# A change to a kernel

A Trainium2 kernel in raw Bass. Each change is traced through the code before it is run; then its result is given, and at the end why.

## The inputs

From the reference program:

~~~python
kernel_name = 'mk_macaron_d1_jaxref_r8_652b7c'
~~~

The reference program's inputs, by name, type and shape:

~~~text
L0_attn_x: float32 [2, 512, 512]
L0_attn_Wq: float32 [4096, 512]
L0_attn_Wk: float32 [1024, 512]
L0_attn_Wv: float32 [1024, 512]
L0_attn_Wo: float32 [512, 4096]
L0_attn_q_norm_w: float32 [128]
L0_attn_k_norm_w: float32 [128]
L0_ffn_gate_w: float32 [1792, 512]
L0_ffn_gate_su: float32 [1792, 4]
L0_ffn_gate_sv: float32 [4, 512]
L0_ffn_up_w: float32 [1792, 512]
L0_ffn_up_su: float32 [1792, 4]
L0_ffn_up_sv: float32 [4, 512]
L0_ffn_down_w: float32 [512, 1792]
L0_ffn_down_su: float32 [512, 4]
L0_ffn_down_sv: float32 [4, 1792]
~~~

## The kernel

This version passes the check below. Parts that the changes do not touch are left out, as marked.

~~~python
import itertools
from collections import namedtuple
from contextlib import ExitStack
import numpy as np
import concourse.bass as bass
from concourse import mybir
F32, F32R, I32 = mybir.dt.float32, mybir.dt.float32r, mybir.dt.int32
ALU = mybir.AluOpType
ACT = mybir.ActivationFunctionType
AX = mybir.AxisListType
P = 128
BANKS = 8
B, S, DM = 2, 512, 512
KC = DM // P
TB = S // P
H, HKV, HD = 32, 8, 128
G = H // HKV
QKVW = (G + 2) * HD
HALF = QKVW // 2
FI = 1792
R = 4
CH = 2
STACK = 2 * 4 * R
# ... lines 24 to 32 left out
COLS = dict(gu0=2 * DM, gu1=2 * DM, down=CH * DM)
START = dict(gu0=0, gu1=2 * DM, down=4 * DM)
# ... lines 35 to 40 left out
PLAIN = (0, STEPS - 1), (0,)
A = ("a11", "a12", "a21", "a22")
MIXES = ("t1", "t2", "t3", "t4")
GATED = ((0, 0), (1, 1), (1, 0), (0, 1))
# ... lines 45 to 50 stand in the diff
FIRST_PAIRED = SEVEN_FROM * B * TB
SEVEN_QKV = {1: ("a11", "b11"), 2: ("a12", "b21"), 6: ("s2", "t2"), 5: ("s1", "t1"), 7: ("s3", "t3"), 4: ("a22", "t4"),
             3: ("s4", "b22")}
QKV_ROOMS = 7
# ... lines 55 to 61 stand in the diff
    with ExitStack() as ctx:
        def sb(name, shape, dt=F32, stack=ctx):
            return stack.enter_context(nc.sbuf_tensor(name, [P, *shape], dt))
        def semaphore(name):
            return ctx.enter_context(nc.semaphore(name))
        full = [semaphore(f"full{i}") for i in range(BANKS)]
        evac = [semaphore(f"evac{i}") for i in range(BANKS)]
        banks = [ctx.enter_context(nc.psum_tensor(f"bank{i}", [P, 512], F32)) for i in range(BANKS)]
        x_in = [semaphore(f"x_in{t}") for t in range(B * TB)]
        fix_in, norm_in, x_out = semaphore("fix_in"), semaphore("norm_in"), semaphore("x_out")
        w_in = {k: semaphore(f"w_in_{k}") for k in (*KINDS, "qkv", "o")}
        x_kept = semaphore("x_kept")
        ring_in, ring_out = ([semaphore(f"ring_{n}{i}") for i in range(2)] for n in ("in", "out"))
        w_out = {k: semaphore(f"w_out_{k}") for k in KINDS}
        fac_in = {k: semaphore(f"fac_in_{k}") for k in KINDS}
        fix_hi, fac_hi, ffn_hi, qkv_hi, o_hi = (semaphore(f"{n}_hi") for n in ("fix", "fac", "ffn", "qkv", "o"))
        xn_hi, d_hi_done, kT_hi_done, qT_hi_done, probT_hi_done, oT_hi_done = (
            semaphore(f"{n}_hi_done") for n in ("xn", "d", "kT", "qT", "probT", "oT"))
        token_sums_hi = semaphore("token_sums_hi")
        rows_copied, v_hi_done, exp_done, prob_done = (semaphore(n) for n in ("rows_copied", "v_hi_done", "exp_done", "prob_done"))
        prob_shared = semaphore("prob_shared")
        fix_lo, fac_lo, ffn_lo, qkv_lo, o_lo = (semaphore(f"{n}_lo") for n in ("fix", "fac", "ffn", "qkv", "o"))
        xn_pool_done = semaphore("xn_pool_done")
        whole_pair_done, token_sums_done, token_sums_lo, qkv_mixed, v_lo_done = (
            semaphore(n) for n in ("whole_pair_done", "token_sums_done", "token_sums_lo", "qkv_mixed", "v_lo_done"))
# ... lines 87 to 92 stand in the diff
            semaphore(n) for n in ("xn_done", "d_done", "sums_done", "root_done", "ln_root_done", "inverse_done", "own"))
        xr, token_sums = [], []
        for u in range(PAIRS):
            with ExitStack() as before:
# ... lines 97 to 103 left out
            sum_h = sb(f"sum_h{u}", [4, 2 * P], F32R)
            with ExitStack() as before:
                sum_f = sb(f"sum{u}", [4, 2 * P], F32, before)
            token_sums.append((sum_f, sum_h, sb(f"sum_l{u}", [4, 2 * P], F32R)))
        xnT_hi, xnT_lo = sb("xnT_hi", [KC, B * S], F32R), sb("xnT_lo", [KC, B * S], F32R)
        xn = sb("xn", [TB, DM])
        ident = sb("ident", [P])
        norm_ws, w_product, q_scale = sb("norm_ws", [2]), sb("w_product", [1]), sb("q_scale", [HKV])
        stats, mv = sb("stats", [B * TB, 6]), sb("mv", [B * TB, 2])
        ROOTS = 2 * (G + 1)
        row_roots = tuple(sb(f"row_root_{n}", [ROOTS]) for n in "myab")
        ln_roots = tuple(sb(f"ln_root_{n}", [TB]) for n in "myab")
        row_root, ln_root = row_roots[1][:, :].rearrange("p (u h) -> p u h", u=2), ln_roots[1]
        bias = sb("bias", [G, S])
        fac, fix = {k: t[0:STACK, :] for k, t in fac_all.items()}, fix_all[0:STACK, :]
# ... lines 119 to 143 left out
        with ExitStack() as last:
            d_hi_1, d_lo_1 = sb("d_hi1", [CH, B, S], F32R, last), sb("d_lo1", [CH, B, S], F32R, last)
            silu_1, d_1 = sb("silu1", [CH, S], F32, last), sb("d1", [CH, S], F32, last)
            sb("rows_end", [3 * 2 * 2 * HALF + 2 * (G + 1) * HD + LEAD * (G + 2) * HD - 2 * CH * B * S - 2 * CH * S], F32, last)
            mix_1, more_1 = mix_room(1, last), more_room(1, last)
        gated = [gated_0, (silu_1, d_1, d_hi_1, d_lo_1)]
        mixes, more = [mix_0, mix_1], [more_0, more_1]
        ahead_h, ahead_l = sb("ahead_h", [3, 2 * HALF], F32R), sb("ahead_l", [3, 2 * HALF], F32R)
        square = sb("square", [2, G + 1, HD])
        rows = sb("rows", [LEAD, G + 2, HD])
        o_h, o_l = sb("o_h", [G, DM], F32R), sb("o_l", [G, DM], F32R)
        v_h, v_l = sb("v_h", [B, TB, HD], F32R), sb("v_l", [B, TB, HD], F32R)
        kT = sb("kT", [2, S], F32R)
        kT_h, kT_l = kT[:, 0, :], kT[:, 1, :]
        qT_h, qT_l = sb("qT_h", [G, P], F32R), sb("qT_l", [G, P], F32R)
        prob = sb("prob", [G, S])
# ... lines 160 to 165 stand in the diff
        room = [early_room, late_room]
        qkv_raw = {name: late_room[0][:, n * 2 * HALF:(n + 1) * 2 * HALF] for n, name in enumerate(("b11", "b12", "b21", "b22"))}
        o_raw = late_room[0][:, 0:G * DM].rearrange("p (k c) -> p k c", k=G)
# ... lines 169 to 173 left out
        def unit(n):
            g, bi = divmod(n, B * TB)
            return g, *divmod(bi, TB)
        def seven(p, s):
            return s not in PLAIN[p]
        def gate_nth(p, s, c, b):
            return (p * STEPS + s) * CH * B + (GATED.index((c, b)) if seven(p, s) else b * CH + c)
# ... lines 181 to 201 left out
        def place(p, block):
            raw, h, l = room[p]
            mixed, mixed_h, mixed_l, _ = more[p]
# ... lines 205 to 222 left out
        QKV_SPLITS = [(g, block) for g in range(HKV) for block in QKV_BLOCKS[g]]
# ... lines 224 to 226 left out
        QKV_MIXES = [(g, block) for g in range(SEVEN_FROM, HKV) for block in ("t1", "t2", "t3", "t4")]
        def qkv_nth(g, block):
            return QKV_SPLITS.index((g, block))
# ... lines 230 to 232 left out
        def in_halves(n):
            return unit(n)[2] == 0 and 0 < n < UNITS - LEAD
        def paired(n):
            return FIRST_PAIRED <= n < UNITS
        def last_with(g, block):
# ... lines 238 to 240 left out
            m = next(m for m, (_, b) in SEVEN_QKV.items() if b == block)
            return results["seven", last - 1, m]
        def probT_nth(n, j):
            turns = sum(unit(u)[2] + 1 for u in range(n))
# ... lines 245 to 250 stand in the diff
            return G // 2 if n in SHARED else G
        results = {}
        def tensor_program():
            made, taken, rotation = [0] * BANKS, [0] * BANKS, [range(BANKS)]
            def result(*key, bank=None):
# ... lines 256 to 262 left out
                return r, banks[r.bank]
# ... lines 264 to 268 left out
            def scale_weights(s, kind):
                pe.wait_ge(fac_lo, SCALES.index((s, kind)) + 1)
                if s == 0:
                    pe.wait_ge(fix_lo, 2 if kind == "down" else 1)
                for half in range(2):
                    r, bank = result("scale", s, kind, half)
# ... lines 275 to 283 left out
            def turn_normed(L, b, blocks=range(TB)):
                for t in blocks:
                    if (L, b, t) in XN_POOL:
                        pe.wait_ge(xn_pool_done, XN_POOL.index((L, b, t)) + 1)
                    else:
                        pe.wait_ge(xn_done, XN_DVE.index((L, b, t)) + 1)
# ... lines 290 to 293 left out
            def gate_up(p, s, c, b, halves=(0, 1)):
                _, w_h, w_l = room[p]
# ... lines 296 to 307 left out
            def first_gate_up(p):
                _, w_h, w_l = room[p]
# ... lines 310 to 332 left out
            def last_down(p, s, b, t):
                _, w_h, w_l = room[p]
                _, _, d_hi, d_lo = gated[p]
# ... lines 336 to 346 left out
            def down(p, s, b, blocks=range(TB)):
                _, w_h, w_l = room[p]
                _, _, d_hi, d_lo = gated[p]
# ... lines 350 to 369 left out
            def product(p, s, m):
                block, tokens, sum_in = SEVEN[m]
                _, w_h, w_l = place(p, block)
# ... lines 373 to 472 left out
            def product_qkv(n, m):
# ... lines 474 to 488 left out
                for k in range(2):
                    w = slice(k * HALF, (k + 1) * HALF)
                    last = matmul3(bank[:, 0:HALF], tokens[k], (w_h[:, w], w_l[:, w]), k == 0 and m in (1, 2, 5), k == 1, True)
                last.then_inc(full[r.bank], 1)
            def turn_rows(n):
                pe.wait_ge(rows_normed, n + 1)
                r, bank = result("turn_q", n)
                for h in range(G):
                    last = pe.transpose(bank[:, h * P:(h + 1) * P], rows[:, n % LEAD, h, :], ident[:, :])
                last.then_inc(full[r.bank], 1)
                r, bank = result("turn_k", n)
                pe.transpose(bank[:, 0:P], rows[:, n % LEAD, G, :], ident[:, :]).then_inc(full[r.bank], 1)
            def scores_by_parts(n):
                keys = (unit(n)[2] + 1) * P
                turned_q, turned_k = results["turn_q", n], results["turn_k", n]
                pe.wait_ge(qT_hi_done, n + 1)
                pe.wait_ge(evac[turned_k.bank], turned_k.nth)
                for heads in ((0, 1), (2, 3)):
                    made_now = [result("scores", n, h) for h in heads]
                    for h, (_, bank) in zip(heads, made_now):
                        pe.matmul(bank[:, 0:keys], qT_h[:, h, :], kT_h[:, 0:keys], start=True, stop=False)
                        pe.matmul(bank[:, 0:keys], qT_h[:, h, :], kT_l[:, 0:keys], start=False, stop=False)
                    if heads[0] == 0:
                        pe.wait_ge(evac[turned_q.bank], turned_q.nth)
                    for h, (r, bank) in zip(heads, made_now):
# ... lines 514 to 525 stand in the diff
                        for head in (h, h + 1):
                            cols = (head - h) * 2 * P
                            pe.matmul(bank[:, cols:cols + 2 * P], qT_h[:, head, :], kT[:, :, 0:P], start=True, stop=False,
                                      skip_group_check=True)
                            last = pe.matmul(bank[:, cols:cols + P], qT_l[:, head, :], kT_h[:, 0:P], start=False, stop=True,
# ... lines 531 to 533 left out
                for h in range(G):
                    r, bank = result("scores", n, h)
                    last = matmul3(bank[:, 0:keys], (qT_h[:, h, :], qT_l[:, h, :]), (kT_h[:, 0:keys], kT_l[:, 0:keys]), True, True)
                    last.then_inc(full[r.bank], 1)
            def turn_probabilities(n):
                for j in range(unit(n)[2] + 1):
# ... lines 540 to 547 left out
            def weigh_values(n):
                _, b, i = unit(n)
# ... lines 550 to 565 left out
            def project_out(n):
                g = unit(n)[0]
# ... lines 568 to 575 left out
            def slot(n):
                ahead = n + LEAD
                first, second = paired(ahead) and n % 2 == 0, paired(ahead) and n % 2 == 1
                if ahead == FIRST_PAIRED:
                    rotation[0] = range(1, BANKS)
                scores(n)
# ... lines 582 to 588 stand in the diff
                    return
                if n:
                    weigh_values(n - 1)
                if first:
                    product_qkv(ahead, 1)
                    product_qkv(ahead, 2)
                elif second:
                    product_qkv(ahead - 1, 5)
# ... lines 597 to 603 stand in the diff
                    project_out(n - 1)
                if first:
                    product_qkv(ahead, 6)
                elif second:
# ... lines 608 to 613 left out
            pe.wait_ge(ident_done, 2)
# ... lines 615 to 636 left out
        def scalar_program():
            def load_first():
                act.dma_start(lo_rows, factor_lo).then_inc(fix_in, 16)
                act.dma_start(fac_raw["gu0"], ffn_fac[0, 0]).then_inc(fac_in["gu0"], 16)
                act.dma_start(xr[TB - 1][:, :], x_rows[TB - 1]).then_inc(x_in[TB - 1], 16)
            def stack_factors(s, kind):
# ... lines 643 to 646 left out
                act.activation(fac[kind], fac_raw[kind], ACT.Copy, scale=LEFT if kind == "down" else RIGHT).then_inc(fac_hi, 1)
            def split(p, s, *blocks):
                for block in blocks:
                    raw, h, _ = place(p, block)
# ... lines 651 to 670 left out
                    act.copy(h, raw).then_inc(ffn_hi, 1)
            def turn_normed(L, b, blocks=range(TB)):
                for t in blocks:
                    r = results["xn", L, b, t]
                    cols = slice(b * S + t * P, b * S + (t + 1) * P)
# ... lines 676 to 679 left out
                    act.copy(xnT_hi[:, :, cols], turned).then_inc(xn_hi, 1)
# ... lines 681 to 683 left out
            def gate(p, s, c, b):
                silu, _, _, _ = gated[p]
                r = results["gate_up", p, s, c, b, 0]
                act.wait_ge(full[r.bank], r.nth)
                act.activation(silu[:, c, :], banks[r.bank][:, :], ACT.Silu).then_inc(evac[r.bank], 1)
            def gated_hi(p, s, c, b):
                _, d, d_hi, _ = gated[p]
                up = results["gate_up", p, s, c, b, 1]
                act.wait_ge(evac[up.bank], up.nth)
                act.copy(d_hi[:, c, b, :], d[:, c, :]).then_inc(d_hi_done, 1)
            def partial_sum(p, s, m, half):
                r = results["product", p, s, m, half]
                act.wait_ge(full[r.bank], r.nth)
                act.copy(more[p][3][:, (1, 6, 7).index(m), half, :], banks[r.bank][:, :]).then_inc(evac[r.bank], 1)
            def silu_of(p, s, c, b):
                silu, _, _, _ = gated[p]
# ... lines 700 to 708 left out
            def product_hi(p, s, c, b):
                _, d, d_hi, _ = gated[p]
# ... lines 711 to 819 left out
            def split_qkv(g, *blocks):
                for block in blocks:
                    if block[0] == "t":
                        act.wait_ge(qkv_mixed, QKV_MIXES.index((g, block)) + 1)
# ... lines 824 to 829 left out
                    act.copy(qkv_place(g, block)[0], qkv_raw[block]).then_inc(qkv_hi, 1)
            def token_sums_round(u):
                act.wait_ge(x_kept, 16 * B * TB)
                act.wait_ge(token_sums_done, 4 * (u + 1))
                act.copy(token_sums[u][1][:, :, :], token_sums[u][0][:, :, :]).then_inc(token_sums_hi, 1)
            def split_o(g, chunks):
# ... lines 836 to 839 left out
                for k in chunks:
                    act.copy(o_h[:, k, :], o_raw[:, k, :]).then_inc(o_hi, 1)
            def project_left(n):
                r = results["left", n]
                act.wait_ge(full[r.bank], r.nth)
                act.copy(rows[:, n % LEAD, 0:LEFT_HEADS, :],
                         banks[r.bank][:, 0:HALF].rearrange("p (h d) -> p h d", h=LEFT_HEADS)).then_inc(evac[r.bank], 1)
            def project_right(n):
                _, b, t = unit(n)
                r = results["right", n]
                act.wait_ge(full[r.bank], r.nth)
                keys_end = HALF - HD
                act.copy(rows[:, n % LEAD, LEFT_HEADS:G + 1, :],
                         banks[r.bank][:, 0:keys_end].rearrange("p (h d) -> p h d", h=G + 1 - LEFT_HEADS)).then_inc(rows_copied, 1)
                act.copy(v_h[:, b, t, :], banks[r.bank][:, keys_end:HALF]).then_inc(v_hi_done, 1)
            def take_sum(n, m):
                r = results["seven", n, m]
                act.wait_ge(full[r.bank], r.nth)
                heads = slice(0, LEFT_HEADS) if m == 1 else slice(LEFT_HEADS, G + 2)
                act.copy(rows[:, (n + (m == 7)) % LEAD, heads, :],
                         banks[r.bank][:, 0:HALF].rearrange("p (h d) -> p h d", h=LEFT_HEADS)).then_inc(evac[r.bank], 1)
            def take_left(n):
                r = results["seven", n, 4]
                act.wait_ge(full[r.bank], r.nth)
                act.copy(rows[:, (n + 1) % LEAD, 0:LEFT_HEADS, :],
                         banks[r.bank][:, 0:HALF].rearrange("p (h d) -> p h d", h=LEFT_HEADS)).then_inc(evac[r.bank], 1)
            def values_hi(n):
                for u, m in ((n, 3), (n + 1, 5)):
                    _, b, t = unit(u)
                    r = results["seven", n, m]
                    act.wait_ge(evac[r.bank], r.nth)
                    act.copy(v_h[:, b, t, :], rows[:, u % LEAD, G + 1, :]).then_inc(v_hi_done, 1)
            def turn_rows(n):
# ... lines 873 to 878 stand in the diff
                act.wait_ge(full[r.bank], r.nth)
                act.activation(qT_h[:, :, :], banks[r.bank][:, :].rearrange("p (h q) -> p h q", h=G), ACT.Copy,
                               scale=q_scale[:, g:g + 1]).then_inc(qT_hi_done, 1)
                if not keys_first(n):
                    turn_keys(n)
            def turn_keys(n):
                t = unit(n)[2]
                r = results["turn_k", n]
                act.wait_ge(full[r.bank], r.nth)
                act.copy(kT_h[:, t * P:(t + 1) * P], banks[r.bank][:, 0:P]).then_inc(kT_hi_done, 1)
            def exponentials(n, heads):
                keys = (unit(n)[2] + 1) * P
                for h in heads:
                    r = results["scores", n, h - h % 2 if in_halves(n) else h]
                    act.wait_ge(evac[r.bank], r.nth)
                    p = prob[:, h, 0:keys]
                    last = act.activation(p, p, ACT.Exp, bias=neg_top[:, h:h + 1], scale=-1.0, accum_out=total[:, h:h + 1])
                    if h == G - 1:
                        last.then_inc(exp_done, 1)
            def probabilities(n):
                keys = (unit(n)[2] + 1) * P
                act.wait_ge(inverse_done, n + 1)
                for h in range(own_heads(n)):
                    p = prob[:, h, 0:keys]
                    act.activation(p, p, ACT.Copy, scale=inverse[:, h:h + 1]).then_inc(prob_done, 1)
            def turn_probabilities(n, blocks=None):
                for j in blocks or range(unit(n)[2] + 1):
                    r = results["turn_prob", n, j]
                    act.wait_ge(full[r.bank], r.nth)
                    act.copy(probT_h[:, j, :, :], banks[r.bank][:, :].rearrange("p (h q) -> p h q", h=G)).then_inc(probT_hi_done, 1)
            def weigh_values(n):
                r = results["values", n]
                act.wait_ge(full[r.bank], r.nth)
                act.copy(oT_h[:, :, :], banks[r.bank][:, :].rearrange("p (h q) -> p h q", h=G)).then_inc(oT_hi_done, 1)
            def late_slot(n):
                exponentials(n, range(G))
                if n == UNITS - LEAD:
                    turn_rows(n + 1)
                probabilities(n)
                if UNITS - LEAD < n < UNITS - 1:
                    turn_rows(n + 1)
                weigh_values(n - 1)
                turn_probabilities(n)
                if n == UNITS - LEAD:
# ... lines 923 to 972 left out
            act.wait_ge(zeroed, 1 + NK)
            act.activation(fix[:, 0:DM], fix_raw[:, 0:DM], ACT.Copy, scale=LEFT).then_inc(fix_hi, 1)
            stack_factors(0, "gu0")
            act.activation(fix[:, DM:2 * DM], fix_raw[:, DM:2 * DM], ACT.Copy, scale=RIGHT).then_inc(fix_hi, 1)
# ... lines 977 to 998 left out
        def vector_program():
# ... lines 1000 to 1042 left out
            def scale_weights(s, kind):
                raw = early_room[0]
                dve.wait_ge(w_in[kind], 16 * (s + 1))
                for half in range(2):
                    r = results["scale", s, kind, half]
                    cols = slice(START[kind] + half * DM, START[kind] + (half + 1) * DM)
                    dve.wait_ge(full[r.bank], r.nth)
                    dve.tensor_tensor(raw[:, cols], banks[r.bank][:, :], raw[:, cols], ALU.mult).then_inc(evac[r.bank], 1)
            def turn_normed(L, b, blocks=range(TB)):
                for t in blocks:
                    r = results["xn", L, b, t]
                    cols = slice(b * S + t * P, b * S + (t + 1) * P)
# ... lines 1055 to 1060 left out
            def gated_up(p, s, c, b):
                silu, d, _, _ = gated[p]
# ... lines 1063 to 1066 left out
            def gated_lo(p, s, c, b):
                _, d, d_hi, d_lo = gated[p]
# ... lines 1069 to 1088 left out
            def add_up(p, s, c, b, half):
                silu, d, _, _ = gated[p]
# ... lines 1091 to 1100 left out
            def gated_product(p, s, c, b):
                silu, d, _, _ = gated[p]
# ... lines 1103 to 1114 left out
            def product_lo(p, s, c, b):
                _, d, d_hi, d_lo = gated[p]
# ... lines 1117 to 1123 left out
            def mix_tokens(p, *ats):
                b12, b22 = whole[:, 0:2, :], whole[:, 2:4, :]
                b11, t2, _, b21 = (mixed_tokens(p, at) for at in range(4))
# ... lines 1127 to 1136 left out
            def mix_lo(p, *ats):
                for at in ats:
                    t_h, t_l = (t[:, at, :, :] for t in mixes[p][:2])
                    if at < 2:
                        dve.wait_ge(mix_done, p * len(MIXES) + MIX_ORDER.index(2 * at + 1) + 1)
                    dve.wait_ge(mix_hi_done, p * len(MIXES) + at + 1)
                    dve.tensor_tensor(t_l, mixed_tokens(p, at), t_h.bitcast(F32), ALU.subtract).then_inc(mix_lo_done, 1)
# ... lines 1144 to 1222 left out
            def from_ffn_to_attention():
# ... lines 1224 to 1233 left out
                turn_normed(1, 1, (0, 1))
                sum_squares(0)
                sum_squares(1)
                pair_roots(0)
                values_lo(2)
                turn_normed(1, 1, (2, 3))
                dve.wait_ge(q_scale_done, 1 + HKV)
                dve.wait_ge(bias_done, 1 + 2 * G)
                turn_rows(0)
                sum_squares(2)
                values_lo(3)
            def values_lo(n):
                _, b, t = unit(n)
                r = results["right", n]
                dve.wait_ge(v_hi_done, n + 1)
                dve.tensor_tensor(v_l[:, b, t, :], banks[r.bank][:, HALF - HD:HALF], v_h[:, b, t, :].bitcast(F32),
                                  ALU.subtract).then_inc(evac[r.bank], 1)
            def sum_squares(n):
                dve.wait_ge(squares_done, n + 1)
                dve.tensor_reduce(sums[:, n % 2, :], square[:, n % 2, :, :], AX.X, ALU.add).then_inc(sums_done, 1)
            def pair_roots(n, at=None, other=None):
                dve.wait_ge(sums_done, n + 2)
                dve.wait_ge(rows_normed, n)
                for step, last in enumerate(inverse_root(row_roots, sums[:, :, :].rearrange("p u h -> p (u h)"), RMS_EPS,
                                                         slice(0, ROOTS), 1.0 / HD)):
                    if step == at:
                        other()
# ... lines 1261 to 1266 stand in the diff
                dve.wait_ge(qT_hi_done, n + 1)
                dve.scalar_tensor_tensor(qT_l[:, :, :], banks[r.bank][:, :].rearrange("p (h q) -> p h q", h=G), q_scale[:, g:g + 1],
                                         qT_h[:, :, :].bitcast(F32), ALU.mult, ALU.subtract).then_inc(evac[r.bank], 1)
                if not keys_first(n):
                    turn_keys(n)
            def turn_keys(n):
                t = unit(n)[2]
                r = results["turn_k", n]
# ... lines 1275 to 1280 stand in the diff
                if in_halves(n):
                    two = [results["scores", n, h] for h in range(0, G, 2)]
                    for h, r in zip(range(0, G, 2), two):
                        dve.wait_ge(full[r.bank], r.nth)
                        rests = banks[r.bank][:, :].rearrange("p (h m c) -> p h m c", h=2, m=2)[:, :, 1, :]
                        own_step(dve.tensor_tensor(prob[:, h:h + 2, 0:P], rests, bias[:, h:h + 2, S - P:S], ALU.add))
                    for h in range(G):
# ... lines 1288 to 1290 left out
                        last = dve.tensor_tensor_reduce(prob[:, h, 0:P], banks[r.bank][:, h % 2 * 2 * P:h % 2 * 2 * P + P],
# ... lines 1292 to 1295 left out
                for h in range(G):
                    r = results["scores", n, h]
                    dve.wait_ge(full[r.bank], r.nth)
                    dve.tensor_tensor_reduce(prob[:, h, 0:keys], banks[r.bank][:, 0:keys], bias[:, h, S - keys:S],
# ... lines 1300 to 1303 left out
            def probabilities(n):
                keys = (unit(n)[2] + 1) * P
                dve.wait_ge(inverse_done, n + 1)
                for h in range(own_heads(n), G):
                    p = prob[:, h, 0:keys]
                    dve.tensor_scalar(p, p, inverse[:, h:h + 1], None, ALU.mult).then_inc(prob_shared, 1)
            def turn_probabilities(n, blocks=None):
                for j in blocks or range(unit(n)[2] + 1):
                    r = results["turn_prob", n, j]
                    dve.wait_ge(probT_hi_done, probT_nth(n, j) + 1)
                    dve.tensor_tensor(probT_l[:, j, :, :], banks[r.bank][:, :].rearrange("p (h q) -> p h q", h=G),
                                      probT_h[:, j, :, :].bitcast(F32), ALU.subtract).then_inc(evac[r.bank], 1)
            def weigh_values(n):
                r = results["values", n]
                dve.wait_ge(oT_hi_done, n + 1)
                dve.tensor_tensor(oT_l[:, :, :], banks[r.bank][:, :].rearrange("p (h q) -> p h q", h=G), oT_h[:, :, :].bitcast(F32),
                                  ALU.subtract).then_inc(evac[r.bank], 1)
            def project_out(n):
# ... lines 1322 to 1326 left out
                dve.tensor_tensor(row if g < HKV - 1 else xr[b * TB + t][:, :], banks[r.bank][:, :], row, ALU.add).then_inc(evac[r.bank], 1)
# ... lines 1328 to 1335 left out
            def output_statistics(n):
                _, b, t = unit(n)
# ... lines 1338 to 1371 left out
            def slot(n):
# ... lines 1373 to 1393 left out
                turn_first = n in (0, FIRST_PAIRED - LEAD)
                if turn_first:
                    turn_rows(n + 1)
                if n % 2 == 0:
                    pair_roots(n + LEAD - 2)
                if paired(ahead):
                    add_products(ahead, 2) if n % 2 == 0 else add_products(ahead - 1, 5)
                if not turn_first:
                    turn_rows(n + 1)
# ... lines 1403 to 1408 left out
                if n == UNITS - 5:
                    output_statistics(UNITS - 6)
                if paired(ahead) and n % 2:
# ... lines 1412 to 1417 stand in the diff
            normal_roots(0, 0)
            normalize(0, 0)
            scale_weights(0, "gu0")
# ... lines 1421 to 1447 left out
        def pool_program():
            def rest(lo, raw, hi):
                return pool.tensor_tensor(lo, raw, hi.bitcast(F32), ALU.subtract)
            def stack_factors(s, kind):
                pool.wait_ge(fac_hi, SCALES.index((s, kind)) + 1)
# ... lines 1453 to 1458 left out
            def mix_weights(p, s, first=True, second=True):
# ... lines 1460 to 1472 left out
                if first:
                    pool.tensor_tensor(s1, a21, a22, ALU.add).then_inc(weights_mixed, 1)
                    pool.wait_ge(weights_mixed, before + 1)
                    pool.tensor_tensor(s2, s1, a11, ALU.subtract).then_inc(weights_mixed, 1)
                if second:
                    pool.tensor_tensor(s3, a11, a21, ALU.subtract).then_inc(weights_mixed, 1)
                    pool.wait_ge(weights_mixed, before + 2)
                    pool.tensor_tensor(s4, a12, s2, ALU.subtract).then_inc(weights_mixed, 1)
# ... lines 1481 to 1487 left out
            def normalize(L, b):
                pool.wait_ge(ln_root_done, LN_ORDER.index((L, b, 0)) + 1)
                pool.wait_ge(qkv_lo, len(QKV_SPLITS))
                for t in range(TB):
                    r = results["xn", L - 1, 1, t]
                    pool.wait_ge(full[r.bank], r.nth)
                    pool.tensor_scalar(xn[:, t, :], xr[b * TB + t][:, :], mv[:, b * TB + t, 0:1], ln_root[:, t:t + 1],
                                       ALU.subtract, ALU.mult).then_inc(xn_pool_done, 1)
# ... lines 1496 to 1500 left out
            def mix_qkv(g, *blocks):
                for block in blocks:
# ... lines 1503 to 1510 left out
                    else:
                        pool.wait_ge(qkv_mixed, QKV_MIXES.index((g, "t1")) + 1)
                    left, right = {"t1": ("b12", "b11"), "t2": ("b22", "t1"), "t3": ("b22", "b12"), "t4": ("b21", "t2")}[block]
                    pool.tensor_tensor(qkv_raw[block], qkv_raw[left], qkv_raw[right], ALU.subtract).then_inc(qkv_mixed, 1)
            def sum_tokens(u):
# ... lines 1516 to 1522 left out
                cols = slice(b * S + t * P, b * S + (t + 2) * P)
# ... lines 1524 to 1537 left out
            def values_lo(n):
                for u in (n, n + 1):
                    _, b, t = unit(u)
# ... lines 1541 to 1546 left out
            def square_rows(n):
# ... lines 1548 to 1555 left out
                pool.tensor_tensor(square[:, n % 2, :, :], row, row, ALU.mult).then_inc(squares_done, 1)
            def norm_rows(n):
# ... lines 1558 to 1560 left out
                pool.tensor_tensor(row, row, by, ALU.mult).then_inc(rows_normed, 1)
# ... lines 1562 to 1633 left out
            pool.memset(fix_all[:, :].bitcast(F32), 0.0).then_inc(zeroed, 1)
            for kind in KINDS:
                pool.memset(fac_all[kind][:, :].bitcast(F32), 0.0).then_inc(zeroed, 1)
            pool.memset(ident[:, :], 0.0).then_inc(ident_done, 1)
            pool.wait_ge(ident_done, 1)
            pool.affine_select(out=ident[:, :], in_=ident[:, :], compare_op=ALU.not_equal, fill=1.0,
                               base=0, pattern=[[-1, P]], channel_multiplier=1).then_inc(ident_done, 1)
# ... lines 1641 to 1646 left out
            rest(fix[:, DM:2 * DM], fix_raw[:, DM:2 * DM], fix[:, DM:2 * DM]).then_inc(fix_lo, 1)
            stack_factors(0, "down")
            split(0, 0, *A, "d0", "d1")
            ffn(0)
            split_qkv(0, *QKV_BLOCKS[0])
            pool.wait_ge(norm_in, 16)
            pool.tensor_tensor(w_product[:, :], norm_ws[:, 0:1], norm_ws[:, 1:2], ALU.mult).then_inc(q_scale_done, 1)
            pool.wait_ge(q_scale_done, 1)
            for g in range(HKV):
                pool.tensor_scalar(q_scale[:, g:g + 1], w_product[:, :], float(HD) ** -0.5 * 2.0 ** g, None,
                                   ALU.mult).then_inc(q_scale_done, 1)
            pool.iota(distance[:, :], pattern=[[1, S]], base=-(S - P), channel_multiplier=-1).then_inc(bias_done, 1)
            pool.wait_ge(bias_done, 1)
            pool.wait_ge(xn_done, XN_DVE.index((1, 0, TB - 1)) + 1)
            for h in range(G):
                pool.tensor_scalar(bias[:, h, :], distance[:, :], float(np.float32(SLOPE0 ** (h + 1))), None,
                                   ALU.mult).then_inc(bias_done, 1)
            pool.wait_ge(bias_done, 1 + G)
            for h in range(G):
                pool.affine_select(out=bias[:, h, :], in_=bias[:, h, :], compare_op=ALU.is_ge, fill=MASKED, base=S - P,
                                   pattern=[[-1, S]], channel_multiplier=1).then_inc(bias_done, 1)
# ... lines 1668 to 1676 left out
        def sync_program():
            def load_factors(s, kind):
                if s:
                    sp.wait_ge(fac_lo, SCALES.index((s - 1, kind)) + 1)
                sp.dma_start(fac_raw[kind], ffn_fac[s, KINDS.index(kind)]).then_inc(fac_in[kind], 16)
            def wait_for_room(p, s, kind):
                if kind == "gu0" and seven(p, s - 1):
                    sp.wait_ge(weights_mixed, 4 * sevens(p, s - 1))
                if kind != "gu0" or s - 1 <= 1:
                    sp.wait_ge(ffn_lo, split_nth(p, s - 1, {"gu0": "a12", "gu1": "a22", "down": "d1"}[kind]) + 1)
            def load_ffn(s, kind):
                if s:
                    wait_for_room(0, s, kind)
                    sp.wait_ge(w_out[kind], 16 * s)
                cols = slice(START[kind], START[kind] + COLS[kind])
                sp.dma_start(early_room[0][:, cols], ffn_w[s, :, cols]).then_inc(w_in[kind], 16)
            def keep_scaled(s, kind):
                r = results["scale", s, kind, 1]
                sp.wait_ge(evac[r.bank], r.nth)
                cols = slice(START[kind], START[kind] + COLS[kind])
                sp.dma_start(scaled[s, :, cols], early_room[0][:, cols]).then_inc(w_out[kind], 16)
            def load_scaled(s, kind):
                if s:
                    wait_for_room(1, s, kind)
                sp.wait_ge(w_out[kind], 16 * (s + 1))
                cols = slice(START[kind], START[kind] + COLS[kind])
                sp.dma_start(late_room[0][:, cols], scaled[s, :, cols]).then_inc(w_in[kind], 16)
            def load_qkv(g):
                if g:
                    sp.wait_ge(o_lo, g * G)
                else:
                    r = results["product", 0, STEPS - 2, 4, 1]
                    sp.wait_ge(full[r.bank], r.nth)
                sp.dma_start(late_room[0][:, :], w_qkv[g]).then_inc(w_in["qkv"], 16)
            def keep_rows(b):
                for t in range(TB):
                    r = results["down", 0, STEPS - 1, b, t]
                    sp.wait_ge(evac[r.bank], r.nth)
                    sp.dma_start(x_between[b * TB + t], xr[b * TB + t][:, :]).then_inc(x_kept, 16)
                if b == B - 1:
                    sp.wait_ge(x_kept, 16 * B * TB)
            def ring_store(n):
                g, b, t = unit(n)
                r = results["out", n]
                sp.wait_ge(evac[r.bank], r.nth)
                if g < HKV - 1:
                    sp.dma_start(x_between[b * TB + t], x_ring[:, n % 2, :]).then_inc(ring_out[n % 2], 16)
            def ring_load(n):
                g, b, t = unit(n)
# ... lines 1726 to 1731 stand in the diff
            sp.dma_start(fix_raw, ffn_fix).then_inc(fix_in, 16)
            for t in range(TB - 1):
                sp.dma_start(xr[t][:, :], x_rows[t]).then_inc(x_in[t], 16)
            for kind in KINDS[1:]:
                sp.dma_start(fac_raw[kind], ffn_fac[0, KINDS.index(kind)]).then_inc(fac_in[kind], 16)
            for t in range(TB):
                sp.wait_ge(x_in[t], 16)
# ... lines 1739 to 1741 left out
            for t in range(TB, B * TB):
                sp.dma_start(xr[t][:, :], x_rows[t]).then_inc(x_in[t], 16)
            sp.dma_start(norm_ws[:, :], norm_w).then_inc(norm_in, 16)
# ... lines 1745 to 1777 left out
            load_o(0)
            keep_rows(1)
            for n in range(2):
# ... lines 1781 to 1786 stand in the diff
                    else:
                        sp.wait_ge(o_lo, HKV * G)
                        for kind in KINDS:
                            load_scaled(0, kind)
                if at == 6 and g < HKV - 1:
# ... lines 1792 to 1800 left out
            for b in range(B):
                for t in range(TB):
# ... lines 1803 to 1805 left out
                    sp.wait_ge(evac[r.bank], r.nth)
                    sp.dma_start(out_rows[b * TB + t], xr[b * TB + t][:, :]).then_inc(x_out, 16)
            for half in range(2):
                r = results["down", 1, STEPS - 1, B - 1, TB - 1, half]
                cols = slice(half * DM // 2, (half + 1) * DM // 2)
                sp.wait_ge(evac[r.bank], r.nth)
                sp.dma_start(out_rows[B * TB - 1][:, cols], xr[B * TB - 1][:, cols]).then_inc(x_out, 16)
            sp.wait_ge(x_out, 16 * (B * TB + 1))
# ... lines 1814 to 1818 left out
def kernel(**inputs):
    import concourse.bacc as bacc
# ... lines 1821 to 1828 left out
    ffn_w = np.concatenate([gate_up[:, c] for c in range(CH)] + [down[:, c] for c in range(CH)], axis=2)
# ... lines 1830 to 1832 left out
    ffn_fac = np.zeros((STEPS, CH + 1, STACK, 2 * P), np.float32)
    four = lambda t: np.tile(t, (1, half // R, 1))
    for c in range(CH):
        ffn_fac[:, c, :half, :P] = four(su_g[:, :, c].transpose(1, 0, 2))
        ffn_fac[:, c, half:, P:] = four(su_u[:, :, c].transpose(1, 0, 2))
    ffn_fac[:, CH, :half] = four(sv_d.transpose(1, 0, 2))
    ffn_fix = np.zeros((STACK, 2 * DM), np.float32)
    ffn_fix[:half, :DM], ffn_fix[half:, :DM] = (np.tile(a[f"ffn_{n}_sv"], (half // R, 1)) for n in ("gate", "up"))
    ffn_fix[:half, DM:] = np.tile(a["ffn_down_su"].T, (half // R, 1))
    place = np.arange(STACK) % half // R
    factor_lo = np.stack([place // 2, place % 2], axis=1).astype(np.float32)
    q = a["attn_Wq"].T.reshape(KC, P, HKV, G * HD)
    k, v = (a[f"attn_{n}"].T.reshape(KC, P, HKV, HD) for n in ("Wk", "Wv"))
    w_qkv = np.concatenate([q, k, v], axis=3).reshape(2, KC // 2, P, HKV, 2, HALF).transpose(3, 2, 0, 4, 1, 5).reshape(HKV, P, KC * QKVW)
    w_o = a["attn_Wo"].T.reshape(HKV, G, P, DM).transpose(0, 2, 1, 3).reshape(HKV, P, G * DM)
    norm_w = np.stack([a["attn_q_norm_w"], a["attn_k_norm_w"]], axis=1)
# ... lines 1849 to 1858 stand in the diff
~~~

## The check

Each version is built for the chip and then run in the instruction-level simulator with its race detector on. The run must end, and the outputs must be finite and agree with the reference within bounds. A version can fail by a data race, a semaphore race, a deadlock, NaN or inf, wrong values, a read of memory that it has not written, or a refusal by the build. The simulator fills memory that was never written with NaN and refuses most reads of bytes that still belong to an earlier tile.

## Change 1, to the kernel above

~~~diff
--- before.py
+++ after.py
@@ -45,6 +45,8 @@
 UNITS = HKV * B * TB
 LEAD = 4
 SHARED = UNITS - 3, UNITS - 1
+SQ = 32
+BLOCKED = range(3, UNITS - 2)
 PAIRS = B * TB // 2
 LEFT_HEADS = HALF // HD
 SEVEN_FROM = 2
@@ -55,7 +57,7 @@
 QKV_BLOCKS = ([dict(b11=0, b12=1, b21=2, b22=3), dict(b11=4, b21=5, b12=6, b22=3)]
               + [dict(b11=0, b21=2, t2=1, t1=4, t3=5, t4=6, b22=3)] * (HKV - SEVEN_FROM))
 Result = namedtuple("Result", "bank nth")
-def build(nc, scaled, x_between, x, ffn_w, ffn_fac, ffn_fix, factor_lo, w_qkv, w_o, norm_w, out):
+def build(nc, scaled, x_between, row_turns, x, ffn_w, ffn_fac, ffn_fix, factor_lo, w_qkv, w_o, norm_w, out):
     pe, act, dve, pool, sp = nc.tensor, nc.scalar, nc.vector, nc.gpsimd, nc.sync
     x_rows = x.rearrange("b (t p) c -> (b t) p c", p=P)
     out_rows = out.rearrange("b (t p) c -> (b t) p c", p=P)
@@ -87,6 +89,8 @@
         squares_done, rows_normed, bias_done, q_scale_done, ident_done, zeroed = (
             semaphore(n) for n in ("squares_done", "rows_normed", "bias_done", "q_scale_done", "ident_done", "zeroed"))
         weights_mixed, whole_done = semaphore("weights_mixed"), semaphore("whole_done")
+        rows_blocked, rows_away, rows_back, q_rest_done, k_rest_done = (
+            semaphore(n) for n in ("rows_blocked", "rows_away", "rows_back", "q_rest_done", "k_rest_done"))
         mix_done, mix_hi_done, mix_lo_done, silu_done, product_done = (
             semaphore(n) for n in ("mix_done", "mix_hi_done", "mix_lo_done", "silu_done", "product_done"))
         xn_done, d_done, sums_done, root_done, ln_root_done, inverse_done, own = (
@@ -160,6 +164,8 @@
         probT_h, probT_l = sb("probT_h", [TB, G, P], F32R), sb("probT_l", [TB, G, P], F32R)
         oT_h, oT_l = sb("oT_h", [G, P], F32R), sb("oT_l", [G, P], F32R)
         x_ring = sb("x_ring", [2, DM])
+        row_blocks = sb("row_blocks", [P // SQ, G + 1, SQ])
+        turned_rows = sb("turned_rows", [P // SQ, G + 1, SQ])
         sums = sb("sums", [2, G + 1])
         neg_top, total, inverse = (sb(n, [G]) for n in ("neg_top", "total", "inverse"))
         whole = bias[:, :, :].rearrange("p g c -> p (g c)").rearrange("p (k c) -> p k c", k=KC)
@@ -245,6 +251,8 @@
             return turns + j
         def keys_first(n):
             return n >= UNITS - 2
+        def blocked_nth(n):
+            return BLOCKED.index(n)
         def tail(p, s, b, t):
             return (p, s, b, t) == (1, STEPS - 1, B - 1, TB - 1)
         def own_heads(n):
@@ -514,12 +522,16 @@
                         pe.matmul(bank[:, 0:keys], qT_l[:, h, :], kT_h[:, 0:keys], start=False, stop=True).then_inc(full[r.bank], 1)
             def scores(n):
                 keys = (unit(n)[2] + 1) * P
-                turned_q, turned_k = results["turn_q", n], results["turn_k", n]
                 if keys_first(n):
                     scores_by_parts(n)
                     return
-                pe.wait_ge(evac[turned_q.bank], turned_q.nth)
-                pe.wait_ge(evac[turned_k.bank], turned_k.nth)
+                if n in BLOCKED:
+                    pe.wait_ge(q_rest_done, blocked_nth(n) + 1)
+                    pe.wait_ge(k_rest_done, blocked_nth(n) + 1)
+                else:
+                    turned_q, turned_k = results["turn_q", n], results["turn_k", n]
+                    pe.wait_ge(evac[turned_q.bank], turned_q.nth)
+                    pe.wait_ge(evac[turned_k.bank], turned_k.nth)
                 if in_halves(n):
                     for h in range(0, G, 2):
                         r, bank = result("scores", n, h)
@@ -582,7 +594,7 @@
                 if ahead >= UNITS:
                     if ahead > UNITS:
                         project_out(n - 2)
-                    if n + 1 < UNITS:
+                    if n + 1 < UNITS and n + 1 not in BLOCKED:
                         turn_rows(n + 1)
                     weigh_values(n - 1)
                     turn_probabilities(n)
@@ -597,7 +609,8 @@
                     product_qkv(ahead - 1, 7)
                 elif ahead < UNITS:
                     project(ahead, "left")
-                turn_rows(n + 1)
+                if n + 1 not in BLOCKED:
+                    turn_rows(n + 1)
                 if ahead < FIRST_PAIRED:
                     project(ahead, "right")
                 if n:
@@ -873,6 +886,12 @@
                 g, _, t = unit(n)
                 if n % (B * TB) == 0:
                     act.wait_ge(q_scale_done, 1 + g + 1)
+                if n in BLOCKED:
+                    act.wait_ge(rows_back, 16 * (P // SQ) * (blocked_nth(n) + 1))
+                    act.activation(qT_h[:, :, :].rearrange("p h (a q) -> p h a q", q=SQ), turned_rows[:, :, 0:G, :].rearrange("p a h q -> p h a q"),
+                                   ACT.Copy, scale=q_scale[:, g:g + 1]).then_inc(qT_hi_done, 1)
+                    act.copy(kT_h[:, t * P:(t + 1) * P].rearrange("p (a q) -> p a q", q=SQ), turned_rows[:, :, G, :]).then_inc(kT_hi_done, 1)
+                    return
                 if keys_first(n):
                     turn_keys(n)
                 r = results["turn_q", n]
@@ -1261,6 +1280,17 @@
                 last.then_inc(root_done, 1)
             def turn_rows(n):
                 g, _, t = unit(n)
+                if n in BLOCKED:
+                    by_square = "p h (a q) -> p h a q"
+                    dve.wait_ge(qT_hi_done, n + 1)
+                    dve.scalar_tensor_tensor(qT_l[:, :, :].rearrange(by_square, q=SQ), turned_rows[:, :, 0:G, :].rearrange("p a h q -> p h a q"),
+                                             q_scale[:, g:g + 1], qT_h[:, :, :].bitcast(F32).rearrange(by_square, q=SQ),
+                                             ALU.mult, ALU.subtract).then_inc(q_rest_done, 1)
+                    cols = slice(t * P, (t + 1) * P)
+                    dve.wait_ge(kT_hi_done, n + 1)
+                    dve.tensor_tensor(kT_l[:, cols].rearrange("p (a q) -> p a q", q=SQ), turned_rows[:, :, G, :],
+                                      kT_h[:, cols].bitcast(F32).rearrange("p (a q) -> p a q", q=SQ), ALU.subtract).then_inc(k_rest_done, 1)
+                    return
                 if keys_first(n):
                     turn_keys(n)
                 r = results["turn_q", n]
@@ -1275,6 +1305,11 @@
                 cols = slice(t * P, (t + 1) * P)
                 dve.wait_ge(kT_hi_done, n + 1)
                 dve.tensor_tensor(kT_l[:, cols], banks[r.bank][:, 0:P], kT_h[:, cols].bitcast(F32), ALU.subtract).then_inc(evac[r.bank], 1)
+            def block_rows(n):
+                dve.wait_ge(rows_normed, n + 1)
+                if blocked_nth(n):
+                    dve.wait_ge(rows_away, 16 * blocked_nth(n))
+                dve.transpose(row_blocks[:, :, :, :], rows[:, n % LEAD, 0:G + 1, :].rearrange("p h (b k) -> p b h k", k=SQ)).then_inc(rows_blocked, 1)
             def scores(n):
                 g, _, i = unit(n)
                 keys = (i + 1) * P
@@ -1412,6 +1447,8 @@
                     add_products(ahead - 1, 3)
                 if n:
                     turn_probabilities(n)
+                if n + 2 in BLOCKED:
+                    block_rows(n + 2)
             for t in range(TB):
                 dve.wait_ge(x_in[t], 16)
                 statistics(t)
@@ -1726,6 +1763,20 @@
                 if n > 1 and unit(n - 2)[0] < HKV - 1:
                     sp.wait_ge(ring_out[n % 2], 16 * (n // 2))
                 sp.dma_start(x_ring[:, n % 2, :], x_between[b * TB + t]).then_inc(ring_in[n % 2], 16)
+            def send_rows(n):
+                nth = blocked_nth(n)
+                away = row_turns[nth % 2]
+                sp.wait_ge(rows_blocked, nth + 1)
+                if nth > 1:
+                    sp.wait_ge(rows_back, 16 * (P // SQ) * (nth - 1))
+                sp.dma_start(away, row_blocks[:, :, :, :].rearrange("p b h t -> p (b h t)")).then_inc(rows_away, 16)
+                if nth:
+                    sp.wait_ge(q_rest_done, nth)
+                    sp.wait_ge(k_rest_done, nth)
+                sp.wait_ge(rows_away, 16 * (nth + 1))
+                for b in range(P // SQ):
+                    sp.dma_start(turned_rows[b * SQ:(b + 1) * SQ, :, :, :].rearrange("k a h t -> k a (h t)"),
+                                 away.rearrange("(a k) (b c) -> b k a c", k=SQ, b=P // SQ)[b]).then_inc(rows_back, 16)
             def load_o(g):
                 sp.wait_ge(qkv_lo, sum(len(blocks) for blocks in QKV_BLOCKS[:g + 1]))
                 sp.dma_start(late_room[0][:, 0:G * DM], w_o[g]).then_inc(w_in["o"], 16)
@@ -1781,6 +1832,8 @@
                 ring_load(n)
             for n in range(UNITS):
                 g, at = divmod(n, B * TB)
+                if n + 1 in BLOCKED:
+                    send_rows(n + 1)
                 if at == 1:
                     if g < HKV - 1:
                         load_qkv(g + 1)
@@ -1849,10 +1902,11 @@
     arrays = {"x": a["attn_x"], "ffn_w": ffn_w, "ffn_fac": ffn_fac, "ffn_fix": ffn_fix, "factor_lo": factor_lo,
               "w_qkv": w_qkv, "w_o": w_o, "norm_w": norm_w}
     arrays = {name: np.ascontiguousarray(v) for name, v in arrays.items()}
-    nc = bacc.Bacc("TRN2", target_bir_lowering=False, num_devices=1, dynamic_dma_scratch_size=4096)
+    nc = bacc.Bacc("TRN2", target_bir_lowering=False, num_devices=1, dynamic_dma_scratch_size=2048)
     args = [nc.dram_tensor(name, v.shape, mybir.dt.from_np(v.dtype), kind="ExternalInput").ap() for name, v in arrays.items()]
     args.append(nc.dram_tensor("y", (B, S, DM), F32, kind="ExternalOutput").ap())
     scaled = nc.dram_tensor("scaled", (STEPS, P, FFN_W), F32, kind="Internal").ap()
     x_between = nc.dram_tensor("x_between", (B * TB, P, DM), F32, kind="Internal").ap()
-    build(nc, scaled, x_between, *args)
+    row_turns = nc.dram_tensor("row_turns", (2, P, (G + 1) * P), F32, kind="Internal").ap()
+    build(nc, scaled, x_between, row_turns, *args)
     return run_bass_kernel_spmd(nc, [arrays], core_ids=[0]).results[0]["y"]
~~~

### Trace

1. The hunks, in order.
   - Constants `SQ = 32` and `BLOCKED = range(3, UNITS - 2)` (units 3 to 61, since UNITS = 8*2*4 = 64).
   - `build` gains the DRAM buffer `row_turns`.
   - Five semaphores: `rows_blocked`, `rows_away`, `rows_back`, `q_rest_done`, `k_rest_done`.
   - SBUF tiles `row_blocks` and `turned_rows`, each [128, 4, 5, 32] F32.
   - Helper `blocked_nth`.
   - PE `scores` waits on the two rest semaphores for blocked units; two PE `turn_rows` calls are skipped for them.
   - ACT `turn_rows` writes `qT_h`, `kT_h` from `turned_rows`.
   - DVE `turn_rows` writes `qT_l`, `kT_l` from `turned_rows`.
   - DVE `block_rows` transposes `rows` into `row_blocks`, called at the end of slot n for n + 2.
   - SP `send_rows` stores to `row_turns` and loads four pieces back, called at the top of iteration n for n + 1.
   - DMA scratch goes from 4096 to 2048, and `row_turns` is [2, 128, 640].

2. Space. Each new tile has 4*5*32*4 = 2560 bytes per partition, 5120 in all; the scratch argument falls by 2048. The full list of tiles is left out, so the total cannot be formed. Growth is small.

3. `block_rows`. Does it read finished rows, and is the transpose legal? `dve.wait_ge(rows_normed, n + 1)` orders it after Pool's normalisation of unit n. `rows[:, n % LEAD, 0:G + 1, :]` is [128, 5, 128], rearranged to [p, b, h, k] = [128, 4, 5, 32]; the output has the same shape, both in SBUF. The Trainium skill's Vector engine page says the DVE transposes 32×32 blocks independently. So with partition 32a + k,
   row_blocks[32a+k, b, h, t] = rows[32a+t, h, 32b+k].
   The previous store must have finished reading `row_blocks`: `dve.wait_ge(rows_away, 16 * blocked_nth(n))` for nth > 0 closes that.

4. `send_rows`, the address map. The store flattens the free dims: away[32a+k, (b h t)]. The load takes `"(a k) (b c) -> b k a c"` at [b], with c = (h t), 5*32 = 160, into `turned_rows[b*32:(b+1)*32]` as [k, a, (h t)]. Hence
   turned_rows[32b+k, a, h, t] = rows[32a+t, h, 32b+k].
   With d = 32b+k, this is feature d of token 32a+t, head h. The destination partition steps are in dim 0 alone, so the DMA is well addressed. The second index of `turned_rows`, counting the partition, is the token block a, the third is the head h (0 to 3 for q, 4 for k).

5. `send_rows`, semaphores. First trip nth = 0: waits `rows_blocked` 1, stores, waits `rows_away` 16, issues four loads, taking `rows_back` to 64. ACT waits 16*4*1 = 64, the full count. Trip nth = 1: other DRAM half; waits rest semaphores 1 before overwriting `turned_rows`. Trip nth = 2: waits `rows_back` 64*(2-1) = 64, so the loads from half 0 have landed before half 0 is rewritten. Last, nth = 58: same form, 64*57. Can a later set's increments meet an earlier wait? Set nth is issued only after `q_rest_done` nth, which follows ACT's wait on 64*nth. No set overlaps another, so the counts are clean.

6. Does DVE's rest imply ACT has finished with `turned_rows`? DVE waits `qT_hi_done` and `kT_hi_done` n + 1 before its two rest instructions, and SP waits for both rest counts. ACT's reads are therefore covered.

7. PE's side. `q_rest_done` and `k_rest_done` at blocked_nth(n) + 1 replace the evac waits, and each follows the corresponding high part. For n = 62 and 63, which are not in BLOCKED, `keys_first` returns into `scores_by_parts`, and that still finds `results["turn_q", n]`. For n = 0, 1, 2 the old branch remains.

8. A wait went with the removed turn: ACT's `full[r.bank]` for `turn_q` n + 1 used to imply that PE had issued and finished scores(n) before `qT_h` is overwritten. Is that still ordered? In `late_slot`, `exponentials(n, range(G))` comes first and waits `evac` of each score bank, which follows those matmuls. In ordinary slots ACT's order stands in the omitted lines 923 to 972, so this stays undecided. On DVE, the position of `scores(n)` before `turn_rows(n + 1)` is likewise in omitted lines.

9. SP liveness. `send_rows(n+1)` in iteration n needs block_rows(n+1), the end of DVE slot n-1, and the rest of unit n, which DVE makes in the same slot earlier. The ring stores between iterations stand in omitted lines 1792 to 1800; whether one blocks SP cannot be read here. Nothing printed forms a cycle.

10. ACT's q read, index by index. The output is `qT_h[:, :, :].rearrange("p h (a q) -> p h a q", q=SQ)`, dims [p, h, a, q] = [128, 4, 4, 32]. The input is `turned_rows[:, :, 0:G, :].rearrange("p a h q -> p a h q")`. Is the input brought to [p, h, a, q]? The pattern has the same order on both sides, so it does nothing: the input dims stay [p, a, h, q] = [128, 4, 4, 32]. G = 32/8 = 4 and P // SQ = 4, so the shapes agree and no shape check can object. Elementwise, output index (h, a) receives input index (first = h, second = a), which by step 4 is token block h of head a. Example: output head 1, block 0 gets head 0's tokens 32 to 63; head 0, block 1 gets head 1's tokens 0 to 31. Only the diagonal h = a is right.

11. Does something downstream undo the swap? DVE's `qT_l` takes the same identity pattern against `qT_h` viewed as [p, h, a, q], so `qT_l` is the correct remainder of the wrongly placed data; high plus low is exactly the swapped q. PE `scores` takes `qT_h[:, h, :]` as the queries of head h, 128 in token order, and the bias and causal mask on the result are per head and per query row. `q_scale` is per partition and group only, so it does not restore the order. k is read as `turned_rows[:, :, G, :]`, [p, a, q], into `kT_h` blocks (a q), which is right. So 12 of 16 blocks of 32 queries are exchanged in every one of units 3 to 61.

12. Size of the error. Scores for most queries come from another head and another token within the tile, still finite and masked, so softmax gives finite but different weights. That happens in 59 of 64 units and feeds every head group's projection, well beyond rounding.

13. Weighing. The swapped head and block indices are certain on every schedule and raise no shape error. The `qT_h` overwrite in step 8 and the SP order in step 9 are only possibilities hidden in omitted lines; the new handshakes in steps 3, 5 and 6 hold. The expected outcome is a completed run with finite outputs that disagree with the reference.

Verdict before the run: it gives wrong values (chance of passing: 4 in 100).

### Result

The version was refused by the build.

~~~text
AssertionError: scalar_tensor_tensor: in0 lowers to [[640, 128], [32, 4], [160, 4], [1, 32]], which has 3 free dimensions of more than one element; the compiler back end takes at most two besides the partition dimension (contiguous dimensions merge: slice or rearrange the operand so that they do, or issue one scalar_tensor_tensor per outer index) (the compiler back end: "ScalarTensorTensor instruction requires 2D or 3D inputs")
  line 1869, in build: vector_program()
  line 1472, in vector_program: slot(n)
  line 1437, in slot: turn_rows(n + 1)
  line 1286, in turn_rows: dve.scalar_tensor_tensor(qT_l[:, :, :].rearrange(by_square, q=SQ), turned_rows[:, :, 0:G, :].rearrange("p a h q -> p h a q"),
~~~

## Trying a fix

In the message, in0 is `turned_rows[:, :, 0:G, :]` after "p a h q -> p h a q". 640 is the partition row, (32, 4) the heads, (160, 4) the token blocks, (1, 32) the queries. The pattern does exchange a and h, contrary to step 10, so the values are placed correctly. But 4*32 is not 160 and 32*1 sits inside a step of 160, so no two free dimensions merge: three remain, and `scalar_tensor_tensor` takes two. The change's DVE branch for BLOCKED units set it off, first for unit 3 in slot 2. The k operand has only (160, 4), (1, 32). A repair has to give each instruction one head. A new tile layout would also alter the DMAs. Each head's instruction increments `q_rest_done`, so its PE and SP waits must count G per unit.

~~~diff
--- before.py
+++ after.py
@@ -527,5 +527,5 @@
                     return
                 if n in BLOCKED:
-                    pe.wait_ge(q_rest_done, blocked_nth(n) + 1)
+                    pe.wait_ge(q_rest_done, G * (blocked_nth(n) + 1))
                     pe.wait_ge(k_rest_done, blocked_nth(n) + 1)
                 else:
@@ -1282,9 +1282,10 @@
                 g, _, t = unit(n)
                 if n in BLOCKED:
-                    by_square = "p h (a q) -> p h a q"
+                    by_square = "p (a q) -> p a q"
                     dve.wait_ge(qT_hi_done, n + 1)
-                    dve.scalar_tensor_tensor(qT_l[:, :, :].rearrange(by_square, q=SQ), turned_rows[:, :, 0:G, :].rearrange("p a h q -> p h a q"),
-                                             q_scale[:, g:g + 1], qT_h[:, :, :].bitcast(F32).rearrange(by_square, q=SQ),
-                                             ALU.mult, ALU.subtract).then_inc(q_rest_done, 1)
+                    for h in range(G):
+                        dve.scalar_tensor_tensor(qT_l[:, h, :].rearrange(by_square, q=SQ), turned_rows[:, :, h, :],
+                                                 q_scale[:, g:g + 1], qT_h[:, h, :].bitcast(F32).rearrange(by_square, q=SQ),
+                                                 ALU.mult, ALU.subtract).then_inc(q_rest_done, 1)
                     cols = slice(t * P, (t + 1) * P)
                     dve.wait_ge(kT_hi_done, n + 1)
@@ -1772,5 +1773,5 @@
                 sp.dma_start(away, row_blocks[:, :, :, :].rearrange("p b h t -> p (b h t)")).then_inc(rows_away, 16)
                 if nth:
-                    sp.wait_ge(q_rest_done, nth)
+                    sp.wait_ge(q_rest_done, G * nth)
                     sp.wait_ge(k_rest_done, nth)
                 sp.wait_ge(rows_away, 16 * (nth + 1))
~~~

Each head's in0 is [p, a, q] with steps 160 and 1, two free dimensions, and output and in1 have the same shape. All four instructions of a unit are counted, by PE (up to 236 over 59 units) and by SP (up to 232) alike. No tile grows. What may remain hidden is the order of ACT's `turn_rows` against PE's earlier scores in ordinary slots, and ACT's own copy with three free dimensions, which was likely built before the vector program and accepted. Chance of passing: 72 in 100.

The patched version passed the check.

The run confirms that with one head to an instruction the build accepts in0, and that the counts of G per unit hold; the patched version was not run on a chip. ACT's copy and the orders left open in steps 8 and 9 passed with it. The patch cures the fault for the check. It gives up the single instruction for all heads. The try's "4*32 is not 160" is not the merging test: 4*160 would have to be 32. Nor does a repair have to give each instruction one head: with one token block to an instruction, heads and queries of in0 merge, and the output and in1 keep two free dimensions, so that form stays within the limit too.

## Why change 1 failed

A dimension merges with the next one inward only when its step equals that one's step times its count. `scalar_tensor_tensor` takes at most two free dimensions after merging; that limit comes from the message. Before the change, in0 was `banks[r.bank][:, :]` with heads and queries contiguous, so its two dimensions merged to [1, 512] and the limit was never near.

On a chip. The build refuses this version, so no program exists and nothing reaches a chip.

The trace in hindsight. Step 10 went wrong. It quotes the input pattern as "p a h q -> p a h q" and calls it a no-op; the code in both engines is `rearrange("p a h q -> p h a q")`, which does swap. The message confirms it: the head step stands before the block step. Unswapped, h and q would have merged to [1, 128], and in0 would have had two free dimensions. The head exchange of steps 10 to 12, and the forecast in step 13, therefore have no basis. The patched version leaves ACT's pattern as it was and passes with values that agree with the reference.

Step 11 looked at the very instruction that was refused but asked only whether its values were right. It assumed that an operand of four dimensions is legal for it. Writing out the steps from the shape [4, 5, 32], as step 4's address map nearly did, and putting them in the order of the code's pattern shows that nothing merges. Step 3 checked the new transpose for legality; the new `scalar_tensor_tensor` got no such check.

The trace named no second fault beyond the false one.

To carry over. When a change feeds `scalar_tensor_tensor` a permuted or sliced view, write each operand's [step, count] list, merge what is contiguous, and count the free dimensions of more than one element that are left: more than two are refused. Copy a rearrange pattern letter by letter before reasoning from it.
